# A change to a kernel

A Trainium2 kernel in Tile. Each change is traced through the code before it is run; then its result is given, and at the end why.

## The inputs

From the reference program:

~~~python
kernel_name = 'mk_macaron_d1_jaxref_r4_f99b67'
~~~

The reference program's inputs, by name, type and shape:

~~~text
L0_attn_x: float32 [4, 1024, 512]
L0_attn_Wq: float32 [512, 512]
L0_attn_bq: float32 [512]
L0_attn_Wk: float32 [128, 512]
L0_attn_bk: float32 [128]
L0_attn_Wv: float32 [128, 512]
L0_attn_bv: float32 [128]
L0_attn_Wo: float32 [512, 512]
L0_attn_bo: float32 [512]
L0_ffn_w_gate_up: float32 [4096, 512]
L0_ffn_w_proj: float32 [512, 2048]
~~~

## The kernel

This version passes the check below.

~~~python
from contextlib import ExitStack
import numpy as np
import concourse.bass as bass
import concourse.tile as tile
from concourse import mybir
from concourse._compat import with_exitstack
from concourse.masks import make_identity
F32 = mybir.dt.float32
BF16 = mybir.dt.bfloat16
F32R = mybir.dt.float32r
AF = mybir.ActivationFunctionType
ALU = mybir.AluOpType
AX = mybir.AxisListType
PSUM = bass.MemoryType.PSUM
DRAM = bass.MemoryType.DRAM
P = 128
D = 512
H = 2048
HQ, HKV, HD = 32, 8, 16
G = HQ // HKV
SLOT = 32
W = 256
GROUP = 64
ROPE_BASE = 10000.0
LN_EPS = 1e-5
RMS_EPS = float(np.finfo(np.float32).eps)
DC = D // P
HC = H // P
@with_exitstack
def tile_macaron_block(
    ctx: ExitStack,
    tc: tile.TileContext,
    x: bass.AP,
    wq: bass.AP,
    bq: bass.AP,
    wk: bass.AP,
    bk: bass.AP,
    wv: bass.AP,
    bv: bass.AP,
    wo: bass.AP,
    bo: bass.AP,
    w_gate_up: bass.AP,
    w_proj: bass.AP,
    cos: bass.AP,
    sin: bass.AP,
    out: bass.AP,
):
    nc = tc.nc
    B, T, _ = x.shape
    NT = T // P
    NB = T // 512
    KV = HKV * HD
    const = ctx.enter_context(tc.tile_pool(name="const", bufs=1))
    xpool = ctx.enter_context(tc.tile_pool(name="xpool", bufs=(2 * NB + 1) * 4))
    small = ctx.enter_context(tc.tile_pool(name="small", bufs=4))
    ident = const.tile([P, P], F32, name="ident")
    make_identity(nc, ident)
    ident16 = const.tile([P, P], BF16, name="ident16")
    nc.vector.tensor_copy(ident16, ident)
    ones = const.tile([P, 1], F32, name="ones")
    nc.gpsimd.memset(ones, 1.0)
    mhalf = const.tile([P, 4], F32, name="mhalf")
    nc.gpsimd.memset(mhalf, -0.5)
    dram = ctx.enter_context(tc.tile_pool(name="dram", bufs=1, space=DRAM))
    d_w = dram.tile([5, P, DC, W], F32, name="d_w")
    ones_r = const.tile([P, P], F32R, name="ones_r")
    nc.vector.tensor_copy(ones_r, ones.to_broadcast([P, P]))
    d_guT = dram.tile([HC, 2, P, D], F32, name="d_guT")
    w_pT = [const.tile([P, D], F32R, name=f"w_pT{c}") for c in range(HC)]
    streamed = ctx.enter_context(tc.tile_pool(name="streamed", bufs=6))
    vs = const.tile([P, NT, HKV, SLOT], F32, name="vs")
    nc.gpsimd.memset(vs[:, :, :, HD:], 1.0)
    xt = {}
    def load_x(b, i):
        t = xpool.tile([P, D], F32, tag="x", name=f"x_{b}_{i}")
        nc.sync.dma_start(t, x[b, i * P : (i + 1) * P, :])
        xt[b, i] = t
    def gate_up_tile(name):
        return streamed.tile([P, DC, P], F32R, tag="guT", name=name)
    def ternary_weights(hc, wp, ps):
        w = wp.tile([P, 12, P], F32, tag="w", name=f"w_{hc}")
        r = slice(hc * P, (hc + 1) * P)
        ru = slice(H + hc * P, H + (hc + 1) * P)
        nc.sync.dma_start(w[:, 0:4, :], w_gate_up[r, :].rearrange("p (c k) -> p c k", k=P))
        nc.sync.dma_start(w[:, 4:8, :], w_gate_up[ru, :].rearrange("p (c k) -> p c k", k=P))
        nc.sync.dma_start(w[:, 8:12, :], w_proj[:, r].rearrange("(c p) k -> p c k", p=P))
        n = 12 * P
        ng = n // GROUP
        def sixteen(name, bufs=1):
            return wp.tile([P, n], BF16, tag=name, name=f"{name}_{hc}", bufs=bufs)
        wb = sixteen("wb", 2)
        nc.scalar.copy(wb, w.rearrange("p c k -> p (c k)"))
        mean = small.tile([P, ng], F32, tag="wmean", name=f"wmean_{hc}")
        nc.vector.tensor_reduce(
            mean, wb.rearrange("p (a k) -> p a k", k=GROUP), AX.X, ALU.add, apply_absolute_value=True
        )
        scale = small.tile([P, ng], BF16, tag="wscale", name=f"wscale_{hc}")
        nc.vector.tensor_scalar(scale, mean, 1.0 / GROUP, 1e-8, ALU.mult, ALU.max)
        wide = sixteen("wide")
        nc.scalar.copy(
            wide.rearrange("p (a k) -> p a k", k=GROUP),
            scale.unsqueeze(2).to_broadcast([P, ng, GROUP]),
        )
        bits = mybir.dt.uint16
        double = sixteen("double")
        nc.vector.tensor_scalar(double.bitcast(bits), wb.bitcast(bits), 0x7FFF, None, ALU.bitwise_and)
        nc.vector.tensor_scalar(double, double, 2.0, None, ALU.mult)
        mask = double
        nc.vector.tensor_tensor(mask, double, wide, ALU.is_gt)
        q = sixteen("wq", 2)
        nc.vector.tensor_scalar(q.bitcast(bits), wb.bitcast(bits), 0x8000, None, ALU.bitwise_and)
        nc.vector.tensor_tensor(q.bitcast(bits), q.bitcast(bits), wide.bitcast(bits), ALU.bitwise_or)
        nc.vector.tensor_tensor(q, q, wb, ALU.subtract)
        nc.vector.tensor_tensor(q, q, wb, ALU.add)
        nc.vector.tensor_tensor(q, q, mask, ALU.mult)
        w_guT = [gate_up_tile(f"guT_{hc}_{part}") for part in range(2)]
        for part in range(3):
            pt = ps.tile([P, DC, P], BF16, tag="gu", name=f"pw_{hc}_{part}")
            for c in range(DC):
                at = (part * DC + c) * P
                nc.tensor.transpose(pt[:, c, :], q[:, at : at + P], ident16)
            if part < 2:
                nc.scalar.copy(w_guT[part], pt)
                nc.sync.dma_start(
                    d_guT[hc, part], w_guT[part].rearrange("p c k -> p (c k)").bitcast(F32)
                )
            else:
                nc.scalar.copy(w_pT[hc].rearrange("p (c k) -> p c k", k=P), pt)
        return w_guT
    def attention_weights(n, wp, ps):
        src, at, r = [
            *[(wq, 0, r) for r in range(DC)],
            (wk, D, 0),
            (wv, D + KV, 0),
            *[(wo, D + 2 * KV, r) for r in range(DC)],
        ][n]
        w = wp.tile([P, D], F32, tag="wa", name=f"wa_{n}")
        nc.sync.dma_start(w, src[r * P : (r + 1) * P, :])
        pt = ps.tile([P, DC, P], F32, tag="gu", name=f"pwa_{n}")
        for c in range(DC):
            nc.tensor.transpose(pt[:, c, :], w[:, c * P : (c + 1) * P], ident)
        wT = wp.tile([P, DC, P], F32, tag="waT", name=f"waT_{n}")
        nc.scalar.copy(wT, pt)
        i, at = divmod(at + r * P, W)
        nc.sync.dma_start(d_w[i, :, :, at : at + P], wT)
    def inverse_root(dst, src, n):
        nc.gpsimd.tensor_tensor(dst, src, mhalf[:, :n], ALU.pow)
    def normal_rows(tiles, label, pool, tag, bufs=1):
        n = len(tiles)
        mv = small.tile([P, n, 2], F32, tag="mv", name=f"mv_{label}")
        for i, t in enumerate(tiles):
            st = small.tile([P, 6], F32, tag="st", name=f"st_{label}_{i}")
            nc.vector.bn_stats(st, t)
            nc.vector.bn_aggr(mv[:, i, :], st)
        var = small.tile([P, n], F32, tag="var", name=f"var_{label}")
        nc.vector.tensor_scalar(var, mv[:, :, 1], LN_EPS, None, ALU.add)
        rstd = small.tile([P, n], F32, tag="rstd", name=f"rstd_{label}")
        inverse_root(rstd, var, n)
        for i, t in enumerate(tiles):
            xn = pool.tile([P, D], F32, tag=tag, name=f"xn_{label}_{i}", bufs=bufs)
            nc.vector.tensor_scalar(
                xn, t, mv[:, i, 0:1], rstd[:, i : i + 1], ALU.subtract, ALU.mult
            )
            yield xn
    def turned(xn, label, ps, tag, dst, low=None):
        pt = ps.tile([P, DC, P], F32, tag=tag, name=f"pxn_{label}")
        for c in range(DC):
            nc.tensor.transpose(pt[:, c, :], xn[:, c * P : (c + 1) * P], ident)
        nc.scalar.copy(dst, pt)
        if low is not None:
            nc.vector.tensor_tensor(low, pt, dst.bitcast(F32), ALU.subtract)
    class FeedForward:
        AHEAD = 3
        def __init__(self, blocks, label, prepare=None, beside=None, begin=1):
            self.blocks, self.label, self.prepare, self.beside = blocks, label, prepare, beside
            self.begin = begin
            self.lag = 1 if prepare is not None else 2
            self.order = [(k, hc) for k in range(len(blocks)) for hc in range(HC)]
            self.inputs, self.pos, self.accs, self.weights = {}, {}, {}, {}
            self.later = []
            self.first = tc.tile_pool(name=f"x{label}", bufs=1, reuse_waits="tile")
            self.even = self.first.__enter__()
        def fetch(self, n, part):
            if n < len(self.order) and (self.prepare is None or self.order[n][0] > 0):
                k, hc = self.order[n]
                t = gate_up_tile(f"guT_{self.label}_{k}_{hc}_{part}")
                nc.sync.dma_start(t.rearrange("p c k -> p (c k)").bitcast(F32), d_guT[hc, part])
                self.weights.setdefault((k, hc), []).append(t)
        def tiles(self, k, some=range(4)):
            b, tb, _ = self.blocks[k]
            return [xt[b, tb * 4 + i] for i in some]
        def normalize(self, k, some, rows, ps, tag):
            if k not in self.inputs:
                pool = self.wp if k % 2 else self.even
                self.inputs[k] = [
                    pool.tile([P, DC, 512], F32R, tag=n, name=f"{n}_{self.label}_{k}", bufs=1)
                    for n in ("xT", "xL")
                ]
            xT, xL = self.inputs[k]
            label = f"{self.label}_{k}_{some[0]}"
            for i, xn in zip(some, normal_rows(self.tiles(k, some), label, rows, "xn")):
                cut = slice(i * P, (i + 1) * P)
                yield lambda: turned(xn, f"{label}_{i}", ps, tag, xT[:, :, cut], xL[:, :, cut])
        def hidden(self, k, hc):
            wp, ps, label = self.wp, self.ps, f"{self.label}_{k}_{hc}"
            gu = []
            for part in range(2):
                pg = ps.tile([P, 512], F32, tag="gu", name=f"gu_{label}_{part}")
                for c in range(DC):
                    for n, xp in enumerate(self.inputs[k]):
                        nc.tensor.matmul(
                            pg,
                            lhsT=self.weights[k, hc][part][:, c, :],
                            rhs=xp[:, c, :],
                            start=(c == 0 and n == 0),
                            stop=(c == DC - 1 and n == 1),
                        )
                gu.append(pg)
                self.fetch(self.order.index((k, hc)) + self.AHEAD, part)
            sg = wp.tile([P, 512], F32, tag="sg", name=f"sg_{label}", bufs=1)
            nc.scalar.activation(sg, gu[0], AF.Silu)
            h = wp.tile([P, 512], F32, tag="h", name=f"h_{label}")
            nc.vector.tensor_tensor(h, sg, gu[1], ALU.mult)
            if hc == 0:
                acc = wp.tile([P, 512], F32, tag="acc", name=f"acc_{label}")
                nc.gpsimd.tensor_tensor(acc, h, h, ALU.mult)
                self.accs[k] = [acc]
            else:
                acc = self.accs[k][0]
                sq = wp.tile([P, 512], F32, tag="sq", name=f"sq_{label}", bufs=1)
                nc.gpsimd.tensor_tensor(sq, h, h, ALU.mult)
                if (k, hc) == self.order[-1]:
                    self.accs[k].append(sq)
                else:
                    nc.gpsimd.tensor_tensor(acc, acc, sq, ALU.add)
            high = wp.tile([P, 512], F32R, tag="high", name=f"high_{label}", bufs=self.lag + 1)
            nc.scalar.copy(high, h)
            low = wp.tile([P, 512], F32R, tag="low", name=f"low_{label}", bufs=self.lag + 1)
            return (high, low), lambda: nc.vector.tensor_tensor(
                low, h, high.bitcast(F32), ALU.subtract
            )
        def project(self, k, hc, parts, some):
            if hc == 0 and 0 in some:
                self.pos[k] = [
                    self.ps.tile([P, D], F32, tag="po", name=f"po_{self.label}_{k}_{i}")
                    for i in range(4)
                ]
            for i in some:
                for n, h in enumerate(parts):
                    nc.tensor.matmul(
                        self.pos[k][i],
                        lhsT=h[:, i * P : (i + 1) * P],
                        rhs=w_pT[hc],
                        start=(hc == 0 and n == 0),
                        stop=(hc == HC - 1 and n == 1),
                    )
        def factors(self, k):
            label = f"{self.label}_{k}"
            pq = self.ps.tile([P, 4], F32, tag="gu", name=f"pq_{label}")
            for i in range(4):
                for n, acc in enumerate(self.accs[k]):
                    nc.tensor.matmul(
                        pq[:, i : i + 1],
                        lhsT=acc[:, i * P : (i + 1) * P],
                        rhs=ones,
                        start=(n == 0),
                        stop=(n == len(self.accs[k]) - 1),
                    )
            ms = small.tile([P, 4], F32, tag="ms", name=f"ms_{label}")
            nc.vector.tensor_scalar(ms, pq, 1.0 / H, RMS_EPS, ALU.mult, ALU.add)
            inv = small.tile([P, 4], F32, tag="inv", name=f"inv_{label}")
            inverse_root(inv, ms, 4)
            half = small.tile([P, 4], F32, tag="half", name=f"half_{label}")
            nc.vector.tensor_scalar(half, inv, 0.5, None, ALU.mult)
            return half
        def end(self, k, half):
            b, tb, which = self.blocks[k]
            new = waiting.pop(0) if which == "z" and waiting else None
            for i, t in enumerate(self.tiles(k)):
                nc.vector.scalar_tensor_tensor(
                    t, self.pos[k][i], half[:, i : i + 1], t, ALU.mult, ALU.add
                )
                if which == "z":
                    at = (tb * 4 + i) * P
                    nc.sync.dma_start(out[b, at : at + P, :], t)
                    if new is not None:
                        nb, ntb = new
                        self.later.append((2 + i, lambda i=i: load_x(nb, ntb * 4 + i)))
        def run(self):
            with tc.tile_pool(name=f"f{self.label}", bufs=2, reuse_waits="tile") as wp, tc.tile_pool(
                name=f"fp{self.label}", bufs=4, space=PSUM, reuse_waits="tile"
            ) as ps:
                self.wp, self.ps = wp, ps
                if 0 not in self.inputs:
                    for turn in self.normalize(0, [0, 1, 2, 3], wp, ps, "gu"):
                        turn()
                if self.prepare is not None:
                    self.chunks()
                else:
                    with tc.manual_schedule():
                        if self.beside is not None:
                            places.slow = True
                        self.chunks()
                        if self.beside is not None:
                            places.slow = False
                            places.rest()
            self.first.__exit__(None, None, None)
        def chunks(self):
            last = len(self.order) - 1
            due = []
            for n, (k, hc) in enumerate(self.order):
                if self.beside is not None:
                    places.piece()
                if self.prepare is not None:
                    made = self.prepare(k, hc, self.ps)
                    if made is not None:
                        self.weights[k, hc] = made
                parts, rest = self.hidden(k, hc)
                due.append((k, hc, parts))
                behind = due.pop(0) if len(due) > self.lag else None
                if behind is not None:
                    self.project(*behind, [0, 1])
                if self.beside is not None:
                    self.beside(self.ps, (n - self.begin) / (last - 1 - self.begin))
                if behind is not None:
                    self.project(*behind, [2, 3])
                    if behind[1] == HC - 1:
                        self.end(behind[0], self.factors(behind[0]))
                rest()
                if k + 1 < len(self.blocks) and 4 <= hc < 12 and hc % 2 == 0:
                    for turn in self.normalize(k + 1, [hc // 2 - 2], self.wp, self.ps, "gu"):
                        self.later.append((hc + 1, turn))
                for step in [step for step in self.later if step[0] == hc]:
                    self.later.remove(step)
                    step[1]()
            for i in range(4):
                for behind in due:
                    self.project(*behind, [i])
                if i == 1:
                    half = self.factors(k)
            self.end(k, half)
            if self.beside is not None:
                self.beside(self.ps, 1.0)
            for _, step in self.later:
                step()
    class Places:
        def __init__(self, pool):
            self.pool, self.order = pool, []
            self.issued, self.allowed, self.over, self.at = 0, 0, set(), {}
            self.pieces, self.slow = [], False
        def load(self, upto=None):
            if upto is not None:
                self.allowed = max(self.allowed, self.order.index(upto) + 1)
            while self.issued < self.allowed:
                n = self.issued
                if n >= 4 and self.order[n - 4] not in self.over:
                    return
                key = self.order[n]
                name = "_".join(map(str, key))
                tiles = [
                    self.pool.tile([P, T], F32R, tag=t, name=f"{t}_{name}") for t in ("p0", "p1", "p2")
                ]
                self.at[key] = tiles
                self.issued += 1
                self.pieces += LOADERS[key[0]](key, tiles)
                if not self.slow:
                    self.rest()
        def piece(self):
            if self.pieces:
                self.pieces.pop(0)()
        def rest(self):
            while self.pieces:
                self.piece()
        def done(self, key):
            self.over.add(key)
            self.load()
    def load_heads(key, tiles):
        _, b, g = key
        q, k = at[b].d_q, at[b].d_k
        sources = [q[g * G * HD : (g + 1) * G * HD].rearrange("m r t -> (m r) t")]
        for part in range(2):
            keys = k[part, g * HD : (g + 1) * HD].rearrange("d r t -> (d r) t")
            sources.append(keys.unsqueeze(0).to_broadcast([G, 2 * HD, T]))
        return [
            lambda t=t, src=src: nc.sync.dma_start(t.bitcast(F32), src)
            for t, src in zip(tiles, sources)
        ]
    def load_weights(n):
        def load(key, tiles):
            pieces = [
                lambda t=t, i=i: nc.sync.dma_start(
                    t.bitcast(F32), d_w[i].rearrange("p c k -> p (c k)")
                )
                for t, i in zip(tiles, range(*n))
            ]
            def tables():
                t = tiles[2].bitcast(F32)
                for src, at, m in ((bq, 0, D), (bk, D, KV), (bv, D + KV, KV)):
                    nc.sync.dma_start(t[:, at : at + m], src.partition_broadcast(P))
                for src, at in ((cos, D + 2 * KV), (sin, D + 2 * KV + NT * HD)):
                    nc.sync.dma_start(t[:, at : at + NT * HD], src.rearrange("p i d -> p (i d)"))
            return pieces + ([tables] if n[0] == 3 and key[1] < B else [])
        return load
    LOADERS = {
        "m": load_heads,
        "s": load_heads,
        "in": load_weights((0, 3)),
        "out": load_weights((3, 5)),
        "t1": lambda key, tiles: [],
        "t2": lambda key, tiles: [],
    }
    def attention_input_output(new, old, then):
        n_in = B if new is None else new.b
        with tc.tile_pool(name=f"ai{n_in}", bufs=1, reuse_waits="tile") as wp, tc.tile_pool(
            name=f"aip{n_in}", bufs=1, space=PSUM, reuse_waits="tile"
        ) as ps:
            put = old.project_out(wp, ps, 2 if new is not None else 6) if old is not None else None
            def follow(i):
                if i == 0:
                    for n in range(then.AHEAD):
                        for part in range(2):
                            then.fetch(n, part)
                for turn in then.normalize(0, [i], wp, ps, "pt"):
                    turn()
            if new is None:
                for i in range(6):
                    put(i, range(DC - 1))
                while old.after:
                    old.after.pop(0)()
                for i in range(NT):
                    put(i, range(DC - 1, DC) if i < 6 else range(DC))
                    if 2 <= i < 6:
                        follow(i - 2)
            else:
                steps = new.project_in(wp, ps)
                for n, step in enumerate(steps):
                    step()
                    if put is not None:
                        if 1 <= n < 3:
                            old.after.pop(0)()
                        for i in {3: (0, 1), 4: (2, 3), 8: (4,)}.get(n, ()):
                            put(i, range(DC))
                    if 5 <= n < 9:
                        follow(n - 5)
                places.done(("in", n_in))
                places.load(("m", n_in, 0))
                if put is not None:
                    for i in range(5, NT):
                        put(i, range(DC))
            for kind in ("out", "t1", "t2"):
                if new is not None or kind == "out":
                    places.done((kind, n_in))
    class Attention:
        STEPS = NB * NT
        ITEMS = NT * 2
        FIRST = 3
        EARLY = (2 * ITEMS + 10) * G
        def __init__(self, b):
            self.b = b
            self.d_q = dram.tile([D, 2, T], F32, tag="d_q", name=f"d_q_{b}", bufs=2)
            self.d_k = dram.tile([2, KV, 2, T], F32, tag="d_k", name=f"d_k_{b}", bufs=2)
            self.d_o = dram.tile([HQ, 2, HD, T], F32, tag="d_o", name=f"d_o_{b}", bufs=2)
            self.aT, self.after, self.when = {}, [], 0
            self.counts, self.turns = [0] * G, [0] * HKV
            self.pm, self.mT, self.mrows = {}, {}, {}
            self.early_rows = None
            self.turning = []
        def project_in(self, wp, ps):
            b = self.b
            w_in, aux = places.at["in", b], places.at["out", b][2].bitcast(F32)
            temporary = [t.bitcast(F32) for k in ("t1", "t2") for t in places.at[k, b]]
            b_qkv = aux[:, : D + 2 * KV]
            cos_sb, sin_sb = (
                aux[:, at : at + NT * HD].rearrange("p (i d) -> p i d", d=HD)
                for at in (D + 2 * KV, D + 2 * KV + NT * HD)
            )
            NH = HQ + HKV
            hh = HD // 2
            xTs, rotated = {}, {}
            def normalize(i):
                xTs[i] = wp.tile([P, DC, P], F32, tag="axT", name=f"axT_{b}_{i}", bufs=2)
                rows = self.early_rows if i == 0 else None
                if rows is None:
                    (rows,) = normal_rows([xt[b, i]], f"a_{b}_{i}", wp, "xn")
                turned(rows, f"a_{b}_{i}", ps, "pt", xTs[i])
            def project(i):
                pq = ps.tile([P, D], F32, tag="pq", name=f"pq_{b}_{i}")
                pkv = ps.tile([P, 2 * KV], F32, tag="pkv", name=f"pkv_{b}_{i}")
                for pd, w in zip((pq[:, :W], pq[:, W:], pkv), w_in):
                    for c in range(DC):
                        nc.tensor.matmul(
                            pd,
                            lhsT=xTs[i][:, c, :],
                            rhs=w.bitcast(F32)[:, c * W : (c + 1) * W],
                            start=(c == 0),
                            stop=(c == DC - 1),
                        )
                qkf, rotf, qcf, qrf = (
                    temporary[n][:, : NH * HD] for n in (i % 2, 2, 3, 4 + i % 2)
                )
                qk, rot, qc, qr = (
                    t.rearrange("p (h d) -> p h d", d=HD) for t in (qkf, rotf, qcf, qrf)
                )
                nc.vector.tensor_tensor(qkf[:, :D], pq, b_qkv[:, :D], ALU.add)
                nc.vector.tensor_tensor(qkf[:, D:], pkv[:, :KV], b_qkv[:, D : D + KV], ALU.add)
                nc.vector.tensor_tensor(
                    vs[:, i, :, :HD],
                    pkv[:, KV:].rearrange("p (h d) -> p h d", d=HD),
                    b_qkv[:, D + KV :].rearrange("p (h d) -> p h d", d=HD),
                    ALU.add,
                )
                c_all = cos_sb[:, i, :].unsqueeze(1).to_broadcast([P, NH, HD])
                s_lo = sin_sb[:, i, :hh].unsqueeze(1).to_broadcast([P, NH, hh])
                s_hi = sin_sb[:, i, hh:].unsqueeze(1).to_broadcast([P, NH, hh])
                nc.gpsimd.tensor_tensor(rot[:, :, :hh], qk[:, :, hh:], s_lo, ALU.mult)
                nc.gpsimd.tensor_tensor(rot[:, :, hh:], qk[:, :, :hh], s_hi, ALU.mult)
                nc.vector.tensor_tensor(qc, qk, c_all, ALU.mult)
                nc.vector.tensor_tensor(qr, qc, rot, ALU.add)
                rotated[i] = qrf
            def turn(i):
                qr = rotated.pop(i)
                at = slice(i * P, (i + 1) * P)
                pt = ps.tile([P, DC, P], F32, tag="pqT", name=f"pqT_{b}_{i}")
                pk = ps.tile([P, P], F32, tag="pkT", name=f"pkT_{b}_{i}")
                for c in range(DC):
                    nc.tensor.transpose(pt[:, c, :], qr[:, c * P : (c + 1) * P], ident)
                nc.tensor.transpose(pk, qr[:, D:], ident)
                high = wp.tile([P, DC + 1, P], F32R, tag="high", name=f"qh_{b}_{i}")
                low = wp.tile([P, DC + 1, P], F32R, tag="low", name=f"ql_{b}_{i}")
                for n, src in ((slice(0, DC), pt), (DC, pk)):
                    nc.scalar.copy(high[:, n], src)
                    nc.vector.tensor_tensor(low[:, n], src, high[:, n].bitcast(F32), ALU.subtract)
                for part, t in enumerate((high, low)):
                    nc.sync.dma_start(
                        self.d_q[:, part, at].rearrange("(c p) t -> p c t", p=P),
                        t[:, :DC, :].bitcast(F32),
                    )
                    for r in range(2):
                        nc.sync.dma_start(self.d_k[part, :, r, at], t[:, DC, :].bitcast(F32))
            def step(i):
                if i < NT:
                    normalize(i)
                if 1 <= i <= NT:
                    project(i - 1)
                if i >= 2:
                    turn(i - 2)
            return [lambda i=i: step(i) for i in range(NT + 2)]
        def divide(self, c, wp):
            b, at = self.b, slice(c * 8, (c + 1) * 8)
            n = 8 * T // P
            narrow = wp.tile([P, n], F32, tag="den", name=f"den_{b}_{c}", bufs=2)
            den = self.d_o[at, 1, 0, :]
            nc.sync.dma_start(narrow, den.rearrange("h (a t) -> h a t", t=n))
            d_r = dram.tile([8, T], F32, tag="d_r", name=f"d_r_{b}_{c}", bufs=2)
            a = wp.tile([P, T], F32, tag="aT", name=f"aT_{b}_{c}", bufs=DC)
            nc.sync.dma_start(a, self.d_o[at, 0])
            def invert():
                nc.vector.reciprocal(narrow, narrow)
                nc.sync.dma_start(d_r.rearrange("h (a t) -> h a t", t=n), narrow)
            def multiply():
                rec = wp.tile([P, T], F32, tag="rec", name=f"rec_{b}_{c}", bufs=1)
                nc.sync.dma_start(rec, d_r.unsqueeze(1).to_broadcast([8, HD, T]))
                nc.gpsimd.tensor_tensor(a, a, rec, ALU.mult)
                self.aT[c] = a
            self.after += [invert, multiply]
        def project_out(self, wp, ps, bufs):
            b = self.b
            w_out = [t.bitcast(F32) for t in places.at["out", b + 1][:2]]
            b_o = wp.tile([P, D], F32, tag="bo", name=f"bo_{b}")
            nc.sync.dma_start(b_o, bo.partition_broadcast(P))
            pas = {}
            def put(i, chunks):
                if 0 in chunks:
                    pas[i] = ps.tile([P, D], F32, tag="pa", name=f"pa_{b}_{i}", bufs=bufs)
                for n, w in enumerate(w_out):
                    for c in chunks:
                        product = nc.tensor.matmul(
                            pas[i][:, n * W : (n + 1) * W],
                            lhsT=self.aT[c][:, i * P : (i + 1) * P],
                            rhs=w[:, c * W : (c + 1) * W],
                            start=(n == 0 and c == 0),
                            stop=(n == 1 and c == DC - 1),
                        )
                        if c == chunks[0] and n == 0:
                            tc.keep_in_program_order(product)
                if DC - 1 in chunks:
                    ao = wp.tile([P, D], F32, tag="ao", name=f"ao_{b}_{i}")
                    nc.vector.tensor_tensor(ao, pas[i], b_o, ALU.add)
                    nc.gpsimd.tensor_tensor(xt[b, i], xt[b, i], ao, ALU.add)
            return put
        def maxima(self, j, ps, bufs, passes):
            g, n = divmod(self.counts[j], self.ITEMS)
            self.counts[j] += 1
            i, half = divmod(n, 2)
            q, *k = places.at["m", self.b, g]
            if g not in self.pm:
                self.pm[g] = ring.tile([P, NT, G, 2], F32, tag="pm", name=f"pm_{self.b}_{g}")
            pm = self.pm[g]
            tag = "sm" if bufs < 4 else "gu"
            s = ps.tile([P, 512], F32, tag=tag, name=f"sm_{self.b}_{g}_{j}_{n}", bufs=bufs)
            at = slice(j * SLOT, (j + 1) * SLOT)
            def step(part):
                if part < 2:
                    nc.tensor.matmul(
                        s,
                        lhsT=q[at, i * P : (i + 1) * P],
                        rhs=k[part][at, half * 512 : (half + 1) * 512],
                        start=(part == 0),
                        stop=(part == 1),
                    )
            def end():
                nc.vector.tensor_reduce(pm[:, i, j, half : half + 1], s, AX.X, ALU.max)
                self.turns[g] += 1
                if self.turns[g] == G * self.ITEMS:
                    self.subtract_maxima(g, ps, bufs)
                    places.done(("m", self.b, g))
            passes.append(step)
            return end
        def subtract_maxima(self, g, ps, bufs):
            b = self.b
            m = small.tile([P, NT, G], F32, tag="m", name=f"m_{b}_{g}", bufs=2)
            nc.vector.tensor_reduce(m, self.pm[g], AX.X, ALU.max, negate=True)
            mst = small.tile([P, G, 2, NT], F32, tag="mst", name=f"mst_{b}_{g}", bufs=2)
            by_head = m.rearrange("p i j -> p j i")
            nc.vector.tensor_copy(mst[:, :, 0, :].bitcast(F32R), by_head)
            nc.vector.tensor_tensor(
                mst[:, :, 1, :].bitcast(F32R), by_head, mst[:, :, 0, :], ALU.subtract
            )
            rows = G * 2 * NT
            tag = "sm" if bufs < 4 else "gu"
            def turn():
                pt = ps.tile([P, 512], F32, tag=tag, name=f"pmT_{b}_{g}", bufs=bufs)
                nc.tensor.transpose(pt[:rows, :P], mst.rearrange("p j r i -> p (j r i)"), ident)
                mrow = small.tile([rows, P], F32R, tag="mrow", name=f"mrow_{b}_{g}", bufs=2)
                nc.vector.tensor_copy(mrow, pt[:rows, :P])
                self.mT[g] = dram.tile([rows, P], F32, tag="d_m", name=f"d_m_{b}_{g}", bufs=HKV)
                nc.sync.dma_start(self.mT[g], mrow.bitcast(F32))
                if g == 0:
                    self.maxima_in(g, ring, 1)
            self.turning.append(turn)
        def maxima_in(self, g, wp, bufs):
            t = wp.tile([P, T], F32R, tag="mT", name=f"mT_{self.b}_{g}", bufs=bufs)
            flat = self.mT[g].rearrange("(j r i) t -> j r (i t)", j=G, r=2)
            for j in range(G):
                nc.sync.dma_start(t[j * SLOT : j * SLOT + 2, :].bitcast(F32), flat[j])
            self.mrows[g] = t
        def early(self, ps, share):
            for at, kind, g in (
                (0.0, "m", 1),
                (0.3, "m", 2),
                (0.5, "s", 0),
                (0.7, "m", self.FIRST),
                (0.8, "s", 1),
            ):
                if share >= at:
                    places.load((kind, self.b, g))
            if self.turning:
                self.turning.pop(0)()
            if sum(self.counts) + G <= min(share, 1.0) * self.EARLY:
                passes, ends = [], []
                for e in range(G):
                    ends.append(self.maxima(sum(self.counts) % G, ps, 4, passes))
                together(passes, ends)
        def heads(self, keep):
            b = self.b
            with tc.tile_pool(name=f"ac{b}", bufs=2, reuse_waits="tile") as wp, tc.tile_pool(
                name=f"acp{b}", bufs=1, space=PSUM, reuse_waits="tile"
            ) as ps, tc.manual_schedule():
                self.run(keep, wp, ps)
        def run(self, keep, wp, ps):
            b = self.b
            o = None
            def scores(g, qh, kc, pair, passes):
                name = f"{b}_{g}_{qh}_{kc}_{pair}"
                s = ps.tile([P, 2, 512], F32, tag="s", name=f"s_{name}", bufs=2)
                keys, queries = slice(kc * P, (kc + 1) * P), slice(qh * 512, (qh + 1) * 512)
                q, *k = places.at["s", b, g]
                def step(part):
                    for e in range(2):
                        r = (2 * pair + e) * SLOT
                        at = slice(r, r + (SLOT if part < 2 else 2))
                        nc.tensor.matmul(
                            s[:, e, :],
                            lhsT=k[part][at, keys] if part < 2 else ones_r[at, :],
                            rhs=(q if part < 2 else self.mrows[g])[at, queries],
                            start=(part == 0),
                            stop=(part == 2),
                        )
                w = wp.tile([P, 2, 512], F32, tag="e", name=f"e_{name}", bufs=4)
                def end():
                    nc.scalar.activation(w, s, AF.Exp, scale=1.0 / HD**0.5)
                passes.append(step)
                return w, end
            def weigh(g, qh, kc, es):
                nonlocal o
                if kc == 0:
                    o = ps.tile([P, 512], F32, tag="o", name=f"o_{b}_{g}_{qh}")
                for j in range(G):
                    nc.tensor.matmul(
                        o[j * SLOT : (j + 1) * SLOT, :],
                        lhsT=vs[:, kc, g, :],
                        rhs=es[j // 2][:, j % 2, :],
                        start=(kc == 0),
                        stop=(kc == NT - 1),
                    )
                if kc == NT - 1:
                    oT = wp.tile([P, 512], F32, tag="oT", name=f"oT_{b}_{g}_{qh}")
                    nc.scalar.copy(oT, o)
                    nc.sync.dma_start(
                        self.d_o[g * G : (g + 1) * G, :, :, qh * 512 : (qh + 1) * 512].rearrange(
                            "j r d t -> (j r d) t"
                        ),
                        oT,
                    )
                    if qh == NB - 1 and g % 2 == 1:
                        self.divide(g // 2, keep)
                        self.when = n
            pattern = [(0, (2, 3), (0,)), (1, (0, 1), (2,)), (0, (2, 3), (1,)), (1, (0, 1), (3,))]
            more = (0, 5, 10, 15)
            late = None
            places.load(("t2", b + 1) if b + 1 < B else ("out", B))
            for n in range(HKV * self.STEPS):
                g, qh, kc = n // self.STEPS, n // NT % NB, n % NT
                if n % self.STEPS == 4 and g > 0:
                    places.done(("s", b, g - 1))
                if n % self.STEPS > 0 and g + 1 < HKV and g + 1 in self.mT and g + 1 not in self.mrows:
                    self.maxima_in(g + 1, wp, 2)
                if self.after and n in (self.when + 7, self.when + 12):
                    self.after.pop(0)()
                if n == HKV * self.STEPS - 8 and b + 1 < B:
                    (at[b + 1].early_rows,) = normal_rows(
                        [xt[b + 1, 0]], f"a_{b + 1}_0", keep, "rec"
                    )
                turn = self.turning.pop(0) if self.turning else None
                first, *sides = pattern[n % 4]
                if n % 16 in more:
                    sides[1] = (2 * first, 2 * first + 1)
                es = {}
                for pair, heads in zip((first, 1 - first), sides):
                    passes, beside = [], []
                    es[pair], end = scores(g, qh, kc, pair, passes)
                    ends = [end]
                    for j in heads:
                        if self.counts[j] < HKV * self.ITEMS:
                            ends.append(self.maxima(j, ps, 3, beside))
                    together(passes, ends, beside, late=pair != first)
                if late is not None:
                    weigh(*late)
                if turn is not None:
                    turn()
                late = g, qh, kc, es
            weigh(*late)
            places.done(("s", b, HKV - 2))
            places.done(("s", b, HKV - 1))
    def together(passes, ends, beside=(), late=False):
        for part in range(3):
            for step in passes:
                step(part)
            for step in beside:
                if part >= late:
                    step(part - late)
        for end in ends:
            end()
    waiting = [(b, tb) for b in range(B) for tb in range(NB)]
    for _ in range(2 * NB + 1):
        b, tb = waiting.pop(0)
        for i in range(4):
            load_x(b, tb * 4 + i)
    with tc.tile_pool(name="wstage", bufs=2) as stage:
        def prepare(k, hc, ps):
            if k == 0:
                return ternary_weights(hc, stage, ps)
            if 2 <= hc < 12:
                attention_weights(hc - 2, stage, ps)
        FeedForward([(0, tb, "a") for tb in range(NB)], "0a", prepare=prepare).run()
    ring = ctx.enter_context(tc.tile_pool(name="ring", bufs=4, side="right"))
    places = Places(ring)
    at = [Attention(b) for b in range(B)]
    for b in range(B):
        places.order += [(kind, b) for kind in ("in", "out", "t1", "t2")]
        places.order += [("m", b, 0), ("m", b, 1), ("m", b, 2), ("s", b, 0)]
        for g in range(Attention.FIRST, HKV):
            places.order += [("m", b, g), ("s", b, g - Attention.FIRST + 1)]
        places.order += [("s", b, g) for g in range(HKV - Attention.FIRST + 1, HKV)]
    places.order.append(("out", B))
    a, z = ([(b, tb, which) for b in range(B) for tb in range(NB)] for which in "az")
    a = a[NB:]
    blocks = []
    for b in range(B):
        n = 2 * NB - 1
        late = [t for t in z if t[0] < b][:n]
        need = [t for t in a if t[0] <= b + 1]
        late = late[: n - len(need)]
        early = a[: n - len(late)]
        a, z = a[len(early) :], z[len(late) :]
        blocks.append(late + early)
    blocks.append(z)
    def stage(b):
        return FeedForward(
            blocks[b],
            f"{b}",
            beside=at[b].early if b < B else None,
            begin=1 if b > 0 else 4,
        )
    places.load(("t2", 0))
    then = stage(0)
    attention_input_output(at[0], None, then)
    for b in range(B):
        then.run()
        with tc.tile_pool(name=f"out{b}", bufs=1, side="right", reuse_waits="tile") as keep:
            at[b].heads(keep)
            then = stage(b + 1)
            attention_input_output(at[b + 1] if b + 1 < B else None, at[b], then)
    then.run()
def rope_tables(t):
    f = np.float32
    inv = f(1.0) / f(ROPE_BASE) ** (np.arange(0, HD, 2, dtype=f) / f(HD))
    ang = np.arange(t, dtype=f)[:, None] * inv[None, :].astype(f)
    c, s = np.cos(ang), np.sin(ang)
    tables = np.concatenate([c, c], 1), np.concatenate([-s, s], 1)
    return [
        np.ascontiguousarray(a.astype(f).reshape(t // P, P, HD).transpose(1, 0, 2)) for a in tables
    ]
_INS = [
    "L0_attn_x",
    "L0_attn_Wq",
    "L0_attn_bq",
    "L0_attn_Wk",
    "L0_attn_bk",
    "L0_attn_Wv",
    "L0_attn_bv",
    "L0_attn_Wo",
    "L0_attn_bo",
    "L0_ffn_w_gate_up",
    "L0_ffn_w_proj",
]
def kernel(**inputs):
    import concourse.bacc as bacc
    from concourse.bass_utils import run_bass_kernel_spmd as run
    nc = bacc.Bacc("TRN2", target_bir_lowering=False, num_devices=1)
    arrays = {f"in_{n}_dram": np.ascontiguousarray(inputs[n]) for n in _INS}
    shape = arrays["in_L0_attn_x_dram"].shape
    arrays["cos_dram"], arrays["sin_dram"] = rope_tables(shape[1])
    args = [
        nc.dram_tensor(n, a.shape, mybir.dt.from_np(a.dtype), kind="ExternalInput").ap()
        for n, a in arrays.items()
    ]
    args.append(nc.dram_tensor("out_0_dram", shape, F32, kind="ExternalOutput").ap())
    with tile.TileContext(nc) as tc:
        tile_macaron_block(tc, *args)
    r = run(nc, [arrays], core_ids=[0])
    return r.results[0]["out_0_dram"]
~~~

## The check

Each version is built for the chip and then run in the instruction-level simulator with its race detector on. The run must end, and the outputs must be finite and agree with the reference within bounds. A version can fail by a data race, a semaphore race, a deadlock, NaN or inf, wrong values, a read of memory that it has not written, or a refusal by the build. The simulator fills memory that was never written with NaN and refuses most reads of bytes that still belong to an earlier tile. Tile gives a tile its slot at its first write; tiles of one tag take their slots in the order in which the code first writes them, while other ready work may be reordered; a deadlock over slots is found when the kernel is built. The race detector takes semaphore waits and drains, with what follows from them, as order. Queue order serves between TensorE's matmuls and transposes, except in the row-tile case below; on another engine it does not order a compute instruction's write after an earlier compute instruction's read, whatever the distance. It also counts as data races, when nothing orders them, two engines on one PSUM bank and 32-partition quadrant, reads included; two matmuls from different row tiles of one tiling mode into one bank and quadrant; and two Pool instructions in which different Q7 cores both read or both write the same 16 partitions, the cores being counted from each operand's start partition. A wait on an engine's compute instruction covers its earlier compute instructions. Most reads of SBUF or PSUM bytes last written under another tensor's name are refused, padding included.

## Change 1, to the kernel above

~~~diff
--- before.py
+++ after.py
@@ -65,9 +65,10 @@
     d_w = dram.tile([5, P, DC, W], F32, name="d_w")
     ones_r = const.tile([P, P], F32R, name="ones_r")
     nc.vector.tensor_copy(ones_r, ones.to_broadcast([P, P]))
-    d_guT = dram.tile([HC, 2, P, D], F32, name="d_guT")
+    d_guT = dram.tile([HC, 2, P, D], BF16, name="d_guT")
     w_pT = [const.tile([P, D], F32R, name=f"w_pT{c}") for c in range(HC)]
     streamed = ctx.enter_context(tc.tile_pool(name="streamed", bufs=6))
+    widened = ctx.enter_context(tc.tile_pool(name="widened", bufs=3))
     vs = const.tile([P, NT, HKV, SLOT], F32, name="vs")
     nc.gpsimd.memset(vs[:, :, :, HD:], 1.0)
     xt = {}
@@ -75,8 +76,12 @@
         t = xpool.tile([P, D], F32, tag="x", name=f"x_{b}_{i}")
         nc.sync.dma_start(t, x[b, i * P : (i + 1) * P, :])
         xt[b, i] = t
-    def gate_up_tile(name):
-        return streamed.tile([P, DC, P], F32R, tag="guT", name=name)
+    def narrow_tile(name):
+        return streamed.tile([P, DC, P], BF16, tag="g16", name=name)
+    def widen(t, name):
+        w = widened.tile([P, DC, P], F32R, tag="guT", name=name)
+        nc.scalar.copy(w, t)
+        return w
     def ternary_weights(hc, wp, ps):
         w = wp.tile([P, 12, P], F32, tag="w", name=f"w_{hc}")
         r = slice(hc * P, (hc + 1) * P)
@@ -113,17 +118,17 @@
         nc.vector.tensor_tensor(q, q, wb, ALU.subtract)
         nc.vector.tensor_tensor(q, q, wb, ALU.add)
         nc.vector.tensor_tensor(q, q, mask, ALU.mult)
-        w_guT = [gate_up_tile(f"guT_{hc}_{part}") for part in range(2)]
+        w_guT = []
         for part in range(3):
             pt = ps.tile([P, DC, P], BF16, tag="gu", name=f"pw_{hc}_{part}")
             for c in range(DC):
                 at = (part * DC + c) * P
                 nc.tensor.transpose(pt[:, c, :], q[:, at : at + P], ident16)
             if part < 2:
-                nc.scalar.copy(w_guT[part], pt)
-                nc.sync.dma_start(
-                    d_guT[hc, part], w_guT[part].rearrange("p c k -> p (c k)").bitcast(F32)
-                )
+                w16 = narrow_tile(f"g16_{hc}_{part}")
+                nc.scalar.copy(w16, pt)
+                nc.sync.dma_start(d_guT[hc, part], w16.rearrange("p c k -> p (c k)"))
+                w_guT.append(widen(w16, f"guT_{hc}_{part}"))
             else:
                 nc.scalar.copy(w_pT[hc].rearrange("p (c k) -> p c k", k=P), pt)
         return w_guT
@@ -177,15 +182,23 @@
             self.lag = 1 if prepare is not None else 2
             self.order = [(k, hc) for k in range(len(blocks)) for hc in range(HC)]
             self.inputs, self.pos, self.accs, self.weights = {}, {}, {}, {}
+            self.narrow = {}
             self.later = []
             self.first = tc.tile_pool(name=f"x{label}", bufs=1, reuse_waits="tile")
             self.even = self.first.__enter__()
+        def fetched(self, n):
+            return n < len(self.order) and (self.prepare is None or self.order[n][0] > 0)
         def fetch(self, n, part):
-            if n < len(self.order) and (self.prepare is None or self.order[n][0] > 0):
+            if self.fetched(n):
                 k, hc = self.order[n]
-                t = gate_up_tile(f"guT_{self.label}_{k}_{hc}_{part}")
-                nc.sync.dma_start(t.rearrange("p c k -> p (c k)").bitcast(F32), d_guT[hc, part])
-                self.weights.setdefault((k, hc), []).append(t)
+                t = self.narrow[n, part] = narrow_tile(f"g16_{self.label}_{k}_{hc}_{part}")
+                nc.sync.dma_start(t.rearrange("p c k -> p (c k)"), d_guT[hc, part])
+        def widen(self, n, part):
+            if self.fetched(n):
+                k, hc = self.order[n]
+                w = widen(self.narrow.pop((n, part)), f"guT_{self.label}_{k}_{hc}_{part}")
+                self.weights.setdefault((k, hc), []).append(w)
+            self.fetch(n + self.AHEAD, part)
         def tiles(self, k, some=range(4)):
             b, tb, _ = self.blocks[k]
             return [xt[b, tb * 4 + i] for i in some]
@@ -203,22 +216,24 @@
                 yield lambda: turned(xn, f"{label}_{i}", ps, tag, xT[:, :, cut], xL[:, :, cut])
         def hidden(self, k, hc):
             wp, ps, label = self.wp, self.ps, f"{self.label}_{k}_{hc}"
+            n = self.order.index((k, hc))
             gu = []
             for part in range(2):
+                self.widen(n + 1, part)
                 pg = ps.tile([P, 512], F32, tag="gu", name=f"gu_{label}_{part}")
                 for c in range(DC):
-                    for n, xp in enumerate(self.inputs[k]):
+                    for low, xp in enumerate(self.inputs[k]):
                         nc.tensor.matmul(
                             pg,
                             lhsT=self.weights[k, hc][part][:, c, :],
                             rhs=xp[:, c, :],
-                            start=(c == 0 and n == 0),
-                            stop=(c == DC - 1 and n == 1),
+                            start=(c == 0 and low == 0),
+                            stop=(c == DC - 1 and low == 1),
                         )
                 gu.append(pg)
-                self.fetch(self.order.index((k, hc)) + self.AHEAD, part)
-            sg = wp.tile([P, 512], F32, tag="sg", name=f"sg_{label}", bufs=1)
-            nc.scalar.activation(sg, gu[0], AF.Silu)
+                if part == 0:
+                    sg = wp.tile([P, 512], F32, tag="sg", name=f"sg_{label}", bufs=1)
+                    nc.scalar.activation(sg, pg, AF.Silu)
             h = wp.tile([P, 512], F32, tag="h", name=f"h_{label}")
             nc.vector.tensor_tensor(h, sg, gu[1], ALU.mult)
             if hc == 0:
@@ -422,6 +437,9 @@
                             then.fetch(n, part)
                 for turn in then.normalize(0, [i], wp, ps, "pt"):
                     turn()
+                if i == 3:
+                    for part in range(2):
+                        then.widen(0, part)
             if new is None:
                 for i in range(6):
                     put(i, range(DC - 1))
@@ -453,8 +471,10 @@
     class Attention:
         STEPS = NB * NT
         ITEMS = NT * 2
+        TOTAL = HKV * ITEMS * G
+        READY = (HKV - 1) * STEPS - 4
         FIRST = 3
-        EARLY = (2 * ITEMS + 10) * G
+        EARLY = (3 * ITEMS - 1) * G
         def __init__(self, b):
             self.b = b
             self.d_q = dram.tile([D, 2, T], F32, tag="d_q", name=f"d_q_{b}", bufs=2)
@@ -733,7 +753,7 @@
                     )
                 turn = self.turning.pop(0) if self.turning else None
                 first, *sides = pattern[n % 4]
-                if n % 16 in more:
+                if n % 16 in more and self.TOTAL - sum(self.counts) > 3 * (self.READY - n):
                     sides[1] = (2 * first, 2 * first + 1)
                 es = {}
                 for pair, heads in zip((first, 1 - first), sides):
~~~

### Trace

1. The hunks, in order.
 - `d_guT` becomes BF16. A pool `widened` (bufs=3) joins `streamed` (bufs=6).
 - `gate_up_tile` is replaced by `narrow_tile` (BF16, tag "g16", `streamed`) and `widen` (F32R, tag "guT", `widened`, ScalarE copy).
 - `ternary_weights`: each part below 2 is copied from PSUM to a g16 tile, stored to DRAM, then widened to a guT tile.
 - `FeedForward`: `fetch` fills g16 tiles only. The new `widen(n, part)` widens tile n and then calls `self.fetch(n + self.AHEAD, part)`.
 - `hidden`: calls `self.widen(n + 1, part)` before each part's matmuls. The fetch after the matmuls goes. Silu moves inside the loop.
 - `follow`: at i == 3, `then.widen(0, part)`.
 - `Attention`: `TOTAL`, `READY`, a larger `EARLY`, and a guard on the `more` steps.

2. Dtypes of the BF16 path. `nc.scalar.copy(w16, pt)` reads bf16 PSUM into bf16 SBUF, and ScalarE may read PSUM in any dtype. `nc.sync.dma_start(d_guT[hc, part], w16...)` is bf16 to bf16 of [128, 512], so there is no cast on an SP queue. The fetch is the same in reverse. `nc.scalar.copy(w, t)` writes F32R, which the matmul reads against F32R `xp`. The values are ternary multiples, rounded to bf16 already in `q`, so nothing is lost. Closed.

3. Space. Before: 6 × 512 × 4 = 12288 bytes per partition. After: 6 × 1024 + 3 × 2048 = 12288. No growth.

4. The fetch distance in a block without `prepare`. `follow(0)` fetches n = 0, 1, 2 in both parts, which is six g16 tiles in six slots. `follow(3)` runs `widen(0, 0)`: it reads tile (0,0), pops it, then fetches (3,0) into the freed slot; part 1 does likewise. `hidden` at n = 0 runs `widen(1, 0)` and fetches (4,0). At any time the live g16 tiles are six at most, and each new one follows the copy that frees a slot. The guT tiles: (0,0) and (0,1) are live, (1,0) takes the third slot before part 0's matmuls, and (1,1) takes the slot of (0,0) after those matmuls. Closed for this kind of block.

5. The first block, "0a", has `prepare` and runs first. `T` is 1024: `w.bitcast(F32)[:, c * W : (c + 1) * W]` with DC·W = 1024 indexes [P, T] tiles, and keys are cut in two halves of 512. So NB = 2, `blocks` has two entries and `order` has 32. `fetched(m)` holds for m ≥ 16.
 Early trips: n = 0 calls `widen(1, ·)`. `fetched(1)` is false, and `fetch(4)` is false too. Only `prepare` takes g16 tiles, two per hc, each freed by its store and its widening copy. Nothing is held.

6. Does the fetch that starts inside trips 12 to 15 leave slots for `prepare`? The calls run by hand:
 - n = 12: prepare takes (12,0), (12,1). `widen(13, ·)` widens nothing, but `self.fetch(n + self.AHEAD, part)` is `fetch(16)`, and the tiles F16,0 and F16,1 are taken.
 - n = 13: prepare takes two, then `fetch(17)` takes two.
 - n = 14: prepare takes two, then `widen(15, ·)` widens nothing and `fetch(18)` takes two.
 - n = 15: prepare(1 tile per part) needs (15,0) first; `hidden` and its `widen(16, ·)` come after it in the code.
 F16, F17 and F18 are six tiles, and their only reader is `widen(self.narrow.pop((n, part)), ...)`, first called with n = 16 at trip 15.

7. So at the first write of w16 for (15,0), the tag "g16" has 6 of 6 slots live: F16,0 F16,1 F17,0 F17,1 F18,0 F18,1. Could the F18 fetches be held back to leave room? They are first written before (15,0) in code order under one tag, so the order is fixed. Could they fail to get slots? No: the tiles of prepare 12, 13 and 14 are released by their own store and widening, which need only earlier things, so all six fetches go through.

8. Could the copy that widens F16,0 be moved ahead of prepare's copies, since this block is outside `manual_schedule`? It writes a guT tile first. The tag "guT" also has the two tiles made by `w_guT.append(widen(w16, f"guT_{hc}_{part}"))` for hc = 15, coded before it. Their first writes must come before F16's, and the first of them reads the g16 tile (15,0). The loop is thus: w16 (15,0) waits for a slot; the slot waits for the widening of F16,0; that guT tile waits behind guT (15,0); and guT (15,0) reads w16 (15,0). No order satisfies it.

9. Check against the old count, to see that the overlap is what changed. The old fetch was `order.index(...) + AHEAD` after the matmuls: n = 13 fetched 16, n = 14 fetched 17, so at prepare(15) four tiles were held and two were needed: 6 of 6. The new call is one trip further on (n + 1 + 3), so 6 are held and at least 1 more is needed: 7 against 6. The narrow tile still counts in the same tag, and `streamed` still has 6 bufs.

10. The remaining places, briefly. Silu at part 0 reads the same `pg` bank after its stop; it writes `sg` before `h` reads it. The loop variable `low` in `hidden` is rebound later to the tile `low`, and the returned lambda reads the tile, so it is sound. `EARLY` = (48 − 1)·4 = 188, or 47 per head; group 2 is reached from 32, its "m" load is allowed at share 0.3, and group 2 does not finish there. `READY` = 7·16 − 4 = 108 and `TOTAL` = 8·16·4 = 512 only thin out the extra maxima; whether each group's maxima still come in time is not followed to the end here.

11. Weighing. The slot loop in "0a" does not hang on timing: it follows from code order in two tags, and is met while the schedule is formed, before any simulation. No value or race fault is seen ahead of it. The forecast is a deadlock over the g16 slots, found at the build.

Verdict before the run: it deadlocks (chance of passing: 4 in 100).

### Result

The version deadlocked.

~~~text
DeadlockException: Deadlock detected!
Tile wa_2_1875 (needed by I-1876, InstDMACopy from kernel.py::143) is waiting for a slot of tag 'wa' of pool 'wstage' (bufs=2); all of that tag's slots are held by wa_0_1765, wa_1_1820.
Tile g16_15_0_1591 (needed by I-1592, InstTensorCopy from kernel.py::129) is waiting for a slot of tag 'g16' of pool 'streamed' (bufs=6); all of that tag's slots are held by g16_0a_1_0_0_1345, g16_0a_1_0_1_1358, g16_0a_1_1_0_1434, g16_0a_1_1_1_1447, g16_0a_1_2_0_1523, g16_0a_1_2_1_1536.
If the tiles on a line above must be live at the same time, raise bufs= for their tag or give some of them another tag.
  line 869, in kernel: with tile.TileContext(nc) as tc:
~~~

## Trying a fix

Steps 6 to 9 found this: `g16_15_0` waits while `g16_0a_1_0_0` to `g16_0a_1_2_1` hold all six slots. `wa_2`, behind `wa_0` and `wa_1`, likely stalls downstream. A repair must restore the old distance only where `prepare` shares "g16"; the call in `widen` sets it without more space.

~~~diff
--- before.py
+++ after.py
@@ -199,5 +199,6 @@
                 w = widen(self.narrow.pop((n, part)), f"guT_{self.label}_{k}_{hc}_{part}")
                 self.weights.setdefault((k, hc), []).append(w)
-            self.fetch(n + self.AHEAD, part)
+            ahead = self.AHEAD if self.prepare is None else self.AHEAD - 1
+            self.fetch(n + ahead, part)
         def tiles(self, k, some=range(4)):
             b, tb, _ = self.blocks[k]
~~~

In "0a", trip 13 now fetches 16 and trip 14 fetches 17: four g16 tiles held, two left for trip 15. Trip 15 widens 16 before 18 follows, so no fetch is skipped. Other blocks keep three ahead, and space is unchanged. Maxima remain the unproved part: after 188 early ones, 324 more at three a step end exactly at step 107, leaving a turn at 108 and a load at 109 before group 7 starts at 112. A hidden ordering fault is the remaining risk. Chance of passing: 85 in 100.

The patched version passed the check.

The run confirms that the six slots suffice once "0a" fetches one entry less ahead; it was not run on a chip. The patch cures the fault for the check. It gives up one trip of fetch distance in "0a", where entry 16 is again fetched at trip 13; the BF16 store, the widening and the maxima changes stay. The maxima hunk passes with the rest, but no run tested it alone. The count of 188 early maxima holds where `begin` is 1 and the stage has 48 trips. For `at[0]`, `begin` is 4, so `early` issues four at each of trips 5 to 47 and four at the end, which is 176. The 336 left exceed 324 by 12, the guard lets 12 extra ones through on the `more` steps, and the last again falls at step 107. The try also said that a repair must restore the old distance. That is one way; the message itself names more `bufs` or another tag.

## Why change 1 failed

The deciding rule is Tile's: a slot is given at a tile's first write, and tiles of one tag are first written in code order. A fetched tile whose only reader comes later in the code than another producer's request on its tag can make room for that request only if the reader can be ordered ahead of it. Here "guT" bars that: the reader writes a guT tile whose first write must follow that of guT (15,0), which reads the very g16 tile that is waiting. Before the change, the fetch after the matmuls at n + 3 left two slots free at hc 15.

On a chip. The build stops while the instructions are being ordered, so no program exists and nothing reaches a chip.

The trace in hindsight. The forecast was right. Steps 6 to 8 decided it, and they hold. Step 9's comparison, four plus two before against six plus at least one after, recounts correctly, as do 12288 bytes, 188, 108 and 512. Step 10 left open whether each group's maxima still arrive in time; the patched version keeps those lines and passes, which settles it for the simulator. The trace did not foresee the `wa` line, likely a follow-on, since it is gone in a run that left tag "wa" alone. It named no second fault, and the run showed none.

To carry over. When a prefetch is issued a trip earlier, recount the live tiles of its tag at the trip where another producer on that tag still needs a slot, and check whether the readers that free slots come later in code order and whether anything, such as the order of first writes in a second tag, keeps them from being ordered ahead.
